# A change to a kernel

A Trainium2 kernel in raw Bass. Each change is traced through the code before it is run; then its result is given, and at the end why.

## The inputs

From the reference program:

~~~python
kernel_name = 'mk_seq_preln_d1_jaxref_r4_6bef95'
~~~

The reference program's inputs, by name, type and shape:

~~~text
L0_attn_x: float32 [16, 512, 256]
L0_attn_Wq: float32 [256, 256]
L0_attn_bq: float32 [256]
L0_attn_Wk: float32 [256, 256]
L0_attn_bk: float32 [256]
L0_attn_Wv: float32 [256, 256]
L0_attn_bv: float32 [256]
L0_attn_Wo: float32 [256, 256]
L0_attn_bo: float32 [256]
L0_attn_J_attn: float32 [16, 16, 16]
L0_attn_lambda_attn: float32 []
L0_ffn_ln_scale: float32 [256]
L0_ffn_ln_bias: float32 [256]
L0_ffn_gate_w: float32 [8, 256]
L0_ffn_Wg: float32 [8, 256, 512]
L0_ffn_Wu: float32 [8, 256, 512]
L0_ffn_Wd: float32 [8, 512, 256]
L0_ffn_sWg: float32 [256, 512]
L0_ffn_sWu: float32 [256, 512]
L0_ffn_sWd: float32 [512, 256]
~~~

## The kernel

This version passes the check below. Parts that the changes do not touch are left out, as marked.

~~~python
import concourse.bass as bass
from concourse import mybir
from contextlib import ExitStack
F32 = mybir.dt.float32
F32R = mybir.dt.float32r
BF16 = mybir.dt.bfloat16
I32 = mybir.dt.int32
ALU = mybir.AluOpType
ACT = mybir.ActivationFunctionType
AX = mybir.AxisListType
P = 128
NB, S, D = 16, 512, 256
H, HD = 16, 16
KT = D // P
TT = S // P
NT = NB * TT
HG = 4
G = H // HG
PG = P // HD
NE, INTER = 8, 512
IT = INTER // P
EPS = 1e-5
MASK = -1e30
NSLOT = 2 * NT + NE - 1
ZR = 3
# ... lines 26 to 28 left out
MROW = STACK
LOADS = 16 * 12
PROLOGUE, TAIL = -1, NB
SHARED_FIRST = 9
class Batch:
    def __init__(self, i, off):
        self.i, self.off = i, off
        self.v = off if isinstance(i, int) and i == 0 else i * 2 + off
        self.par = off % 2
        self.fixed = isinstance(i, int)
    def plus(self, k):
        return Batch(self.i, self.off + k)
    def half(self):
        return self.off // 2 if self.fixed else self.i + self.off // 2
    def at_least(self, n):
        return (not self.fixed) or self.off >= n
    def at_most(self, n):
        return (not self.fixed) or self.off <= n
# ... lines 47 to 76 left out
    for at, (step, pl, kind, j, rel) in enumerate(PIECES):
# ... lines 78 to 90 left out
def build(nc, x, wqT, bq, wkT, bk, wvT, bv, woT, bo, J, lam, lns, lnb, gwT, Wg, Wu, Wd, sWg, sWu, sWd, out):
# ... lines 92 to 94 left out
    x1_d = nc.dram_tensor("x1_d", [NB, P, TT, D], F32, kind="Internal").ap()
    ys_d = nc.dram_tensor("ys_d", [NT, P, D], F32, kind="Internal").ap()
# ... lines 97 to 99 left out
    with top:
        def sbt(ctx, name, shape, dt=F32):
            return ctx.enter_context(nc.sbuf_tensor(name, shape, dt))
# ... lines 103 to 106 left out
        xs_zeroed = top.enter_context(nc.semaphore("xs_zeroed"))
# ... lines 108 to 110 left out
        with ExitStack() as c:
            moe_stages(nc, c, sbt, lns, lnb, gwT, Wg, Wu, Wd, sWg, sWu, sWd, out,
                       x1_d, ys_d, xs_d, yo_d, ident, ones, mv2, eps)
def attention_stage(nc, ctx, sbt, x_v, wqT, bq, wkT, bk, wvT, bv, woT, bo, J, lam,
                    k_parts, q_parts, x1_d, xs_d, ident, ones, mv2, eps, xs_zeroed):
    def sb(name, shape, dt=F32):
        return sbt(ctx, name, shape, dt)
    def sem(name):
        return ctx.enter_context(nc.semaphore(name))
    wq = sb("wq", [P, KT, D])
    wk = sb("wk", [P, KT, D])
    wv = sb("wv", [P, KT, D])
    wo = sb("wo", [P, KT, D])
    bq_c = sb("bq_c", [P, 2])
    bk_c = sb("bk_c", [P, 2])
    bv_b = sb("bv_b", [P, D])
    bo_b = sb("bo_b", [P, D])
    lam_b = sb("lam_b", [P, 1])
    jb = sb("jb", [P, 2, P])
    ident_bf = sb("ident_bf", [P, P], BF16)
    mask_bf = sb("mask_bf", [P, P], BF16)
    mv1 = sb("mv1", [P, NT, 2])
    rstd1 = sb("rstd1", [P, NT])
# ... lines 134 to 153 stand in the diff
            for r in range(4):
                sp.dma_start(xs1[:, r], x_v[r]).then_inc(s_x[r], 16)
            with sp.Fori(1, NB // 4) as i:
                for r in range(4):
                    sp.wait_ge(s_st, (i - 1) * 16 + 4 * r + 4)
                    sp.nop(nofuse=True)
                    sp.dma_start(xs1[:, r], x_v[bass.ds(i * 4 + r, 1)].rearrange("o p t d -> (o p) t d")).then_inc(s_x[r], 16)
            sp.wait_ge(s_w, 16 * 11)
            sp.nop(nofuse=True)
            sp.wait_ge(s_j, 16 * H)
            sp.nop(nofuse=True)
        @block.scalar
        def _(act):
            for t, src in ((wq, wqT), (wk, wkT), (wv, wvT), (wo, woT)):
                act.dma_start(t[:], src.rearrange("(k p) n -> p k n", p=P)).then_inc(s_w, 16)
            for g in range(2):
                for t, src in ((bq_c, bq), (bk_c, bk)):
                    act.dma_start(t[:, g:g + 1], src[g * P:(g + 1) * P].rearrange("(p o) -> p o", o=1)).then_inc(s_w, 16)
            act.dma_start(bv_b[:], bv.rearrange("(o n) -> o n", o=1).to_broadcast([P, D])).then_inc(s_w, 16)
            act.dma_start(bo_b[:], bo.rearrange("(o n) -> o n", o=1).to_broadcast([P, D])).then_inc(s_w, 16)
            act.dma_start(lam_b[:], lam.rearrange("(o n) -> o n", o=1).to_broadcast([P, 1])).then_inc(s_w, 16)
            act.wait_ge(s_jz, 1)
            for h in range(H):
                r = (h % PG) * HD
                act.dma_start(jb[r:r + HD, h // PG, r:r + HD], J[h]).then_inc(s_j, 16)
            act.wait_ge(s_ep, 1)
            act.wait_ge(s_cp, NB)
            nc.scalar.activation(rstd1[:], mv1[:, :, 1], ACT.Sqrt, bias=eps[:, 0:1]).then_inc(s_sq, 1)
        @block.gpsimd
        def _(pool):
            nc.gpsimd.memset(jb[:], 0.0).then_inc(s_jz, 1)
            nc.gpsimd.memset(zrows[:], 0.0)
            nc.gpsimd.memset(ident[:], 0.0).then_inc(s_id0, 1)
            nc.gpsimd.memset(ident_bf[:], 0.0).then_inc(s_id0, 1)
            nc.gpsimd.memset(mask_bf[:], 0.0).then_inc(s_id0, 1)
            nc.gpsimd.memset(ones[:], 1.0).then_inc(s_id0, 1)
            pool.wait_ge(s_id0, 4)
            for t in (ident, ident_bf):
                nc.gpsimd.affine_select(out=t[:], in_=t[:], compare_op=ALU.not_equal, fill=1.0, base=0,
                                        pattern=[[-1, P]], channel_multiplier=1).then_inc(s_id, 1)
            nc.gpsimd.affine_select(out=mask_bf[:], in_=mask_bf[:], compare_op=ALU.is_ge, fill=MASK, base=0,
                                    pattern=[[-1, P]], channel_multiplier=1).then_inc(s_id, 1)
            pool.wait_ge(s_w, 16 * 11)
            pool.wait_ge(s_j, 16 * H)
            nc.gpsimd.tensor_scalar(jb[:], jb[:], lam_b[:, 0:1], None, ALU.mult).then_inc(s_id, 1)
        @block.vector
        def _(dve):
            nc.vector.memset(eps[:], EPS).then_inc(s_ep, 1)
            def stats(i, r, first):
                dve.wait_ge(s_x[r], i * 16 + 16 if not first else 16)
# ... lines 204 to 242 left out
    ps_rows = [ctx.enter_context(nc.psum_tensor(f"ps_rows{r}", [P, S], F32)) for r in range(2)]
    ps_cols = [ctx.enter_context(nc.psum_tensor(f"ps_cols{r}", [P, 2, S], F32)) for r in range(2)]
    ps_o = ctx.enter_context(nc.psum_tensor("ps_o", [P, S], F32))
    ps_m = ctx.enter_context(nc.psum_tensor("ps_m", [P, S], F32))
# ... lines 247 to 283 left out
    def _(pe):
        def piece(b, n, place):
            for kind, j, d, before in pieces_at(b, n, place):
                if before:
                    pe.wait_ge(taken[before[0]], count(*before))
                if kind == "xt":
                    pe.wait_ge(xn_ready, d.v + 1)
                    for t in range(TT):
                        mm = nc.tensor.transpose(ps_m[:, t * P:(t + 1) * P], xn[:, t, j * P:(j + 1) * P], ident[:])
                elif kind in ("k", "q"):
                    pe.wait_ge(taken["xt"], count("xt", 1, d))
                    w = wk if kind == "k" else wq
                    for k in range(KT):
                        mm = nc.tensor.matmul(ps_m[:], w[:, k, j * P:(j + 1) * P], xT[:, k], start=k == 0, stop=k == KT - 1)
                elif kind == "qj":
                    pe.wait_ge(kth_done, d.v * 4 + 3 + j)
                    mm = nc.tensor.matmul(ps_m[:], jb[:, j], th[:, j], start=True, stop=True)
                elif kind == "v":
                    for tt in range(2):
                        t = 2 * j + tt
                        for k in range(KT):
                            mm = nc.tensor.matmul(ps_m[:, tt * D:(tt + 1) * D], xT[:, k, t * P:(t + 1) * P], wv[:, k],
                                                  start=k == 0, stop=k == KT - 1)
                elif kind == "mt":
                    pe.wait_ge(nm_ready, d.v * G + j + 1)
                    for t in range(TT):
                        mm = nc.tensor.transpose(ps_m[:, t * P:(t + 1) * P], nm[:, t].bitcast(F32), ident[:])
                elif kind == "ot":
                    pe.wait_ge(o_taken, d.v * G + j + 1)
                    for t in range(TT):
                        mm = nc.tensor.transpose(ps_m[:, t * P:(t + 1) * P], osb[:, t * P:(t + 1) * P], ident[:])
                elif kind == "ont":
                    pe.wait_ge(taken["ot"], count("ot", G - 1, d))
                    for t in range(TT):
                        mm = nc.tensor.transpose(ps_m[:, t * P:(t + 1) * P], on[:, d.par, t, j * P:(j + 1) * P], ident[:])
                elif kind == "out":
                    pe.wait_ge(taken["ont"], count("ont", 1, d))
                    for tt in range(2):
                        t = 2 * j + tt
                        for k in range(KT):
                            mm = nc.tensor.matmul(ps_m[:, tt * D:(tt + 1) * D], onT[:, k, t * P:(t + 1) * P], wo[:, k],
                                                  start=k == 0, stop=k == KT - 1)
                mm.then_inc(ready[kind], 1)
        def rows(b, n, h):
# ... lines 328 to 339 left out
            bank = ps_rows[h % 2]
# ... lines 341 to 344 left out
        def cols(b, n, pair):
# ... lines 346 to 350 left out
            for e in range(2):
                hh = slot(b, g) + 2 * pair + e
                mm = nc.tensor.matmul(ps_cols[pair][:, e, jt * P:S], ks[0:MROW + 2, hh, jt * P:(jt + 1) * P],
                                      qs[0:MROW + 2, hh, jt * P:S], start=True, stop=True)
            mm.then_inc(cols_ready, 1)
        def pv(b, n):
# ... lines 357 to 362 left out
            for h in range(HG):
                mm = nc.tensor.matmul(ps_o[2 * HD * h:2 * HD * (h + 1), jt * P:S], vt[:, b.par, jt, g * HG + h],
# ... lines 365 to 450 left out
    def _(dve):
# ... lines 452 to 517 left out
        def statistics(d, t):
# ... lines 519 to 521 left out
            if t == TT - 1:
# ... lines 523 to 528 left out
                at = d.v * TT
# ... lines 530 to 585 left out
    def _(sp):
# ... lines 587 to 643 left out
        def batch(b):
            for n in range(STEPS):
# ... lines 646 to 668 left out
                if n in (9, 10, 11) and b.at_least(0) and b.at_most(NB - 2):
                    at = b.v * ZR + n - 9
# ... lines 671 to 686 left out
def moe_stages(nc, ctx, sbt, lns, lnb, gwT, Wg, Wu, Wd, sWg, sWu, sWd, out,
               x1_d, ys_d, xs_d, yo_d, ident, ones, mv2, eps):
    pos = sbt(ctx, "pos", [P, NT, 2], I32)
    wgt = [sbt(ctx, f"wgt{r}", [P, NT]) for r in range(2)]
    slot_e = sbt(ctx, "slot_e", [1, NSLOT], I32)
    rstd2 = sbt(ctx, "rstd2", [P, NT])
    shared_weights = (sWg, sWu, sWd)
    with ExitStack() as c:
        xall = sbt(c, "xall", [P, NT, D])
# ... lines 696 to 710 left out
def gate_stage(nc, ctx, sbt, lns, lnb, gwT, x1_d, ident, mv2, eps, rstd2, rr, logits, gws, gwb):
    def sb(name, shape, dt=F32):
        return sbt(ctx, name, shape, dt)
    def sem(name):
        return ctx.enter_context(nc.semaphore(name))
    RING = 4
# ... lines 717 to 722 left out
    ps_t = [ctx.enter_context(nc.psum_tensor(f"ps_gt{r}", [P, S], F32)) for r in range(4)]
    ps_l = [ctx.enter_context(nc.psum_tensor(f"ps_gl{r}", [P, TT, NE], F32)) for r in range(2)]
    w_loaded = sem("wg_loaded")
# ... lines 726 to 742 left out
        for t, src in ((gw, gwT),):
# ... lines 744 to 756 left out
    def _(pe):
        def step(i, r):
# ... lines 759 to 761 left out
            for k in range(KT):
                bank = KT * (r % 2) + k
                if later or r >= 2:
                    pe.wait_ge(turned_taken, (b - 2) * KT + k + 1)
                for t in range(TT):
                    mm = nc.tensor.transpose(ps_t[bank][:, t * P:(t + 1) * P], x1[:, r, t, k * P:(k + 1) * P], ident[:])
                mm.then_inc(turned, 1)
            if later or r >= 1:
                products(b - 1, (r - 1) % 2, later or r >= 3)
        def products(b, par, later):
# ... lines 772 to 774 left out
            for t in range(TT):
                for k in range(KT):
                    mm = nc.tensor.matmul(ps_l[par][:, t], xT[:, par, k, t * P:(t + 1) * P], gws[:, k],
                                          start=k == 0, stop=k == KT - 1)
            mm.then_inc(lg_ready, 1)
# ... lines 780 to 783 left out
    def _(act):
        nc.scalar.activation(rstd2[:], mv2[:, :, 1], ACT.Sqrt, bias=eps[:, 0:1]).then_inc(root, 1)
        def step(i, r):
            b = i * RING + r
            for k in range(KT):
                act.wait_ge(turned, b * KT + k + 1)
                if not isinstance(i, int) or r >= 2:
                    act.wait_ge(lg_ready, b - 1)
                nc.scalar.activation(xT[:, r % 2, k], ps_t[KT * (r % 2) + k][:], ACT.Copy).then_inc(turned_taken, 1)
# ... lines 793 to 796 left out
    def _(dve):
        dve.wait_ge(w_loaded, 16 * 5)
        for k in range(KT):
            nc.vector.tensor_scalar(gwb[:, k], gw[:, k], bi[:, k:k + 1], None, ALU.mult)
            nc.vector.tensor_scalar(gws[:, k], gw[:, k], sc[:, k:k + 1], None, ALU.mult).then_inc(gw_ready, 1)
        dve.wait_ge(root, 1)
        nc.vector.reciprocal(rstd2[:], rstd2[:]).then_inc(rs_ready, 1)
        dve.wait_ge(rs_ready, 1)
        nc.vector.tensor_tensor(v3[:], mv2[:, :, 1], rstd2[:], ALU.mult).then_inc(rs_ready, 1)
        dve.wait_ge(rs_ready, 2)
        nc.vector.tensor_tensor(v3[:], v3[:], rstd2[:], ALU.mult).then_inc(rs_ready, 1)
        def step(i, r):
            b = i * RING + r
            dve.wait_ge(lg_ready, b + 1)
            o = logits[:, b * TT:(b + 1) * TT] if isinstance(i, int) else logits[:, bass.ds(b * TT, TT)]
            nc.vector.tensor_copy(o, ps_l[r % 2][:]).then_inc(lg_taken, 1)
        over_fours(dve, step)
        dve.wait_ge(root, 2)
# ... lines 815 to 820 stand in the diff
            return sbt(ctx, name + tag, shape, dt)
        def sem(name):
# ... lines 823 to 850 stand in the diff
    def has(self, s):
        return s.at_least(0) and s.at_most(self.count - 1)
# ... lines 853 to 860 stand in the diff
        if s.at_least(2):
            eng.wait_ge(self.y_taken, (s.v - 1) * 2)
            eng.nop(nofuse=True)
        eng.dma_start(self.x1[:, s.par], self.batch_of(self.x1_d, s)).then_inc(self.x1_loaded[s.par], 16)
    def store(self, eng, s):
        if not self.has(s):
            return
        ys_v = self.ys_d.rearrange("(c t) p d -> c p t d", t=TT)
        for j in range(2):
# ... lines 870 to 875 stand in the diff
        nc = self.nc
# ... lines 877 to 909 stand in the diff
            self.gate_up(pe, s, 0)
        if self.has(s.plus(-1)):
            self.down(pe, s.plus(-1))
        if self.has(s):
            for i in range(1, IT):
                self.gate_up(pe, s, i)
                if i == 2:
                    self.transposes(pe, s.plus(1))
    def copies(self, act, s):
        if not self.has(s):
            return
        for k in range(KT):
# ... lines 922 to 928 stand in the diff
        for i in range(IT):
            act.wait_ge(self.g_ready, s.v * IT + i + 1)
# ... lines 931 to 938 stand in the diff
        dve.wait_ge(self.x1_loaded[s.par], (s.half() + 1) * 16)
        if s.at_least(2):
            dve.wait_ge(self.xt_ready, (s.v - 1) * KT)
        for t in range(TT):
            at = (s.v + self.base) * TT + t
            if s.fixed:
                m, rs = self.mv2[:, at, 0:1], self.rstd2[:, at:at + 1]
            else:
                m, rs = self.mv2[:, bass.ds(at, 1), 0], self.rstd2[:, bass.ds(at, 1)]
            a = self.nc.vector.tensor_scalar(self.x2[:, s.par, t], self.x1[:, s.par, t], m, rs, ALU.subtract, ALU.mult)
        a.then_inc(self.x2_ready, 1)
# ... lines 950 to 957 stand in the diff
            if s.at_least(1):
                dve.wait_ge(self.y_stored[j], s.v * 16)
# ... lines 960 to 969 stand in the diff
    step(Batch(0, 0))
    step(Batch(0, 1))
    with eng.Fori(0, pairs) as i:
        step(Batch(i, 2))
        step(Batch(i, 3))
    for s in range(2 + 2 * pairs, 2 + 2 * pairs + tail):
        step(Batch(0, s))
def route_stage(nc, ctx, sbt, x1_d, xall, ones, mv2, rr, logits, gws, gwb, pos, wgt, slot_e):
    def sb(name, shape, dt=F32):
        return sbt(ctx, name, shape, dt)
    def sem(name):
        return ctx.enter_context(nc.semaphore(name))
    lower = sb("lower", [P, P])
    sgb = sb("sgb", [P, 2, NE])
    a = sb("ra", [P, NT, NE])
    b = sb("rb", [P, NT, NE])
    prob = sb("prob", [P, NT, NE])
    oh = [sb(f"oh{r}", [P, NT, NE]) for r in range(2)]
    rank = sb("rank", [P, NT, NE])
    m1 = sb("m1", [P, NT])
    m2 = sb("m2", [P, NT])
    cc = sb("cc", [P, NT])
    desc = sb("desc", [P, NE])
    one64 = sb("one64", [P, NT])
# ... lines 994 to 1000 left out
    ps_s = ctx.enter_context(nc.psum_tensor("ps_s", [P, 2, NE], F32))
# ... lines 1002 to 1016 left out
    def _(pe):
        for c, w in enumerate((gws, gwb)):
            for k in range(KT):
                mm = nc.tensor.matmul(ps_s[:, c], ones[:], w[:, k], start=k == 0, stop=k == KT - 1)
# ... lines 1021 to 1049 left out
    def _(dve):
# ... lines 1051 to 1059 left out
        def tt(o, x, y, op):
# ... lines 1061 to 1090 left out
        tt(rank[:], oh[0][:], oh[1][:], ALU.add).then_inc(chosen, 1)
# ... lines 1092 to 1102 left out
        then(nc.vector.tensor_scalar(tot[:], tot[:], float(P), None, ALU.mult))
        then(nc.vector.tensor_tensor_scan(incl[:], one64[:, 0:NE], tot[:], 0.0, ALU.mult, ALU.add))
        then(tt(base[:], incl[:], tot[:], ALU.subtract))
        then(tt(rank[:], rank[:], over_t(base[:]), ALU.add))
        for r in range(2):
            then(tt(a[:], rank[:], oh[r][:], ALU.mult))
            then(nc.vector.tensor_reduce(cc[:], a[:], AX.X, ALU.add))
            nc.vector.tensor_copy(pos[:, :, r], cc[:]).then_inc(pos_ready, 1)
            dve.wait_ge(pos_ready, r + 1)
        then(tt(cmp_[:], start[:].unsqueeze(2).to_broadcast([1, NSLOT, NE]),
                incl[0:1].unsqueeze(1).to_broadcast([1, NSLOT, NE]), ALU.is_ge))
        then(nc.vector.tensor_reduce(cnt[:], cmp_[:], AX.X, ALU.add))
        then(nc.vector.tensor_scalar(slot_e[:], cnt[:], float(NE - 1), None, ALU.min))
def scatter_stage(nc, ctx, sbt, shared_weights, x1_d, xall, ys_d, xs_d, ident, mv2, rstd2, pos):
    FIRST, RING = SHARED_FIRST, 4
    idx = [sbt(ctx, f"idx{q}", [P, 2], I32) for q in range(RING)]
    row = [sbt(ctx, f"row{q}", [P, D]) for q in range(RING)]
    staged = ctx.enter_context(nc.semaphore("staged"))
    normed = ctx.enter_context(nc.semaphore("normed"))
    scattered = [ctx.enter_context(nc.semaphore(f"scattered{q}")) for q in range(RING)]
    se = SharedExpert(nc, ctx, sbt, "_1", 0, FIRST, shared_weights, x1_d, ys_d, ident, mv2, rstd2)
    block = ctx.enter_context(nc.Block())
    def rounds(eng, step):
        over_rounds(eng, (FIRST - 3) // 2, FIRST - 1 - (FIRST - 3) // 2 * 2, step)
# ... lines 1127 to 1134 stand in the diff
                se.load(sp, s.plus(1))
        rounds(sp, step)
        for j in range(2):
            sp.wait_ge(se.y_stored[j], FIRST * 16)
# ... lines 1139 to 1160 stand in the diff
                    norm_tile(s, 2 * i)
                    norm_tile(s, 2 * i + 1)
                se.vector_unit(dve, s, i)
        rounds(dve, step)
    @block.gpsimd
    def _(pool):
        def stage(t, q, n):
# ... lines 1168 to 1179 stand in the diff
                                             row[q][:], None).then_inc(scattered[q], 16)
        stage(0, 0, None)
        for q in range(1, RING):
            stage(q, q, None)
            scatter(q - 1)
        with pool.Fori(1, NT // RING) as i:
# ... lines 1186 to 1192 stand in the diff
def expert_stage(nc, ctx, sbt, Wg, Wu, Wd, xs_d, yo_d, ident, slot_e):
    def sb(name, shape, dt=F32):
        return sbt(ctx, name, shape, dt)
    def sem(name):
        return ctx.enter_context(nc.semaphore(name))
    GU = KT * INTER
    w_hi = sb("w_hi", [P, NE, 3, GU], F32R)
    w_lo = sb("w_lo", [P, NE, 3, GU], BF16)
    w_in = sb("w_in", [P, 3, GU])
    xr = sb("xr", [P, 2, D])
# ... lines 1203 to 1205 left out
    sg = sb("sg_e", [P, 2, INTER])
    h = sb("h_e", [P, 2, INTER])
    h_hi = sb("h_hi", [P, 2, IT, P], F32R)
    h_lo = sb("h_lo", [P, 2, IT, P], F32R)
    h_bf = sb("h_bf", [P, 2, IT, P], BF16)
    y = sb("y_e", [P, 2, D])
    ps_x = ctx.enter_context(nc.psum_tensor("ps_x", [P, KT, P], F32))
# ... lines 1213 to 1219 stand in the diff
    w0_hi = sem("w0_hi")
    p_hi = sem("p_hi")
    x_loaded = [sem(f"xe_loaded{r}") for r in range(2)]
    tx_ready = sem("tx_ready")
    xh_ready = sem("xh_ready")
    xb_ready = sem("xb_ready")
# ... lines 1226 to 1229 left out
    h_ready = sem("he_ready")
# ... lines 1231 to 1234 left out
    y_ready = sem("ye_ready")
    y_taken = sem("ye_taken")
# ... lines 1237 to 1240 left out
    def over_slots(eng, step):
        for s in range(3):
            step(Batch(0, s))
        with eng.Fori(0, (NSLOT - 5) // 2) as i:
# ... lines 1245 to 1253 left out
    def _(sp):
        for r in range(2):
            sp.dma_start(xr[:, r], xs_v[r]).then_inc(x_loaded[r], 16)
        def step(s):
# ... lines 1258 to 1261 left out
            if exists(s.plus(-2)):
                d = s.plus(-2)
                sp.wait_ge(y_taken, d.v + 1)
# ... lines 1265 to 1270 left out
    def _(pool):
        def load(e):
            for m, src in enumerate((Wg, Wu, Wd)):
                pool.dma_start(w_in[:, m].rearrange("p (k n) -> p k n", k=KT if m < 2 else IT),
                               src[e].rearrange("(k p) n -> p k n", p=P)).then_inc(w_loaded, 16)
        load(0)
        for e in range(1, NE):
            pool.wait_ge(w_ready, e * PARTS)
            load(e)
            pool.wait_ge(w_loaded, (e + 1) * 3 * 16)
            for m in range(3):
                nc.gpsimd.tensor_copy(w_hi[:, e, m], w_in[:, m]).then_inc(p_hi, 1)
# ... lines 1283 to 1287 left out
    def _(pe):
        def expert(s):
            at = slot_e[0:1, s.off:s.off + 1] if s.fixed else slot_e[0:1, bass.ds(s.v, 1)]
            return pe.value_load(at, min_val=0, max_val=NE - 1)
        def product(bank, n, hi, lo, bf, m, e, ready, count):
            width = GU // n
            w = [t[:, bass.ds(e, 1), m].rearrange("p o n -> p (o n)") for t in (w_hi, w_lo)]
            for at, (part, side) in enumerate(((hi, 0), (bf, 1), (lo, 0))):
                if ready:
                    pe.wait_ge(ready[at], count)
                for k in range(n):
                    mm = nc.tensor.matmul(bank, part[:, k], w[side][:, k * width:(k + 1) * width],
                                          start=at == 0 and k == 0, stop=at == 2 and k == n - 1)
            return mm
        def turn_rows(s):
            pe.wait_ge(x_loaded[s.par], (s.half() + 1) * 16)
            if s.at_least(1):
                for taken_by in (xh_ready, xl_ready):
                    pe.wait_ge(taken_by, s.v)
            for k in range(KT):
                mm = nc.tensor.transpose(ps_x[:, k], xr[:, s.par, k * P:(k + 1) * P], ident[:])
            mm.then_inc(tx_ready, 1)
        def gate(s, e):
# ... lines 1311 to 1313 left out
            product(ps_g[:], KT, x_hi[:, s.par], x_lo[:, s.par], x_bf[:, s.par], 0, e,
                    (xh_ready, xb_ready, xl_ready), s.v + 1).then_inc(g_ready, 1)
        def up(s, e):
            if s.at_least(1):
                pe.wait_ge(h_ready, s.v)
            product(ps_u[:], KT, x_hi[:, s.par], x_lo[:, s.par], x_bf[:, s.par], 1, e, None, 0).then_inc(u_ready, 1)
        def turn_hidden(s):
            pe.wait_ge(h_ready, s.v + 1)
            if s.at_least(1):
                for taken_by in (hh_ready, hl_ready):
                    pe.wait_ge(taken_by, s.v)
            for k in range(IT):
                mm = nc.tensor.transpose(ps_h[:, k], h[:, s.par, k * P:(k + 1) * P], ident[:])
# ... lines 1327 to 1335 stand in the diff
                e = expert(s)
                gate(s, e)
            if exists(s.plus(-1)):
# ... lines 1339 to 1348 stand in the diff
    def _(act):
        def take_rows(s):
            act.wait_ge(tx_ready, s.v + 1)
            if s.at_least(2):
                act.wait_ge(u_ready, s.v - 1)
            nc.scalar.activation(x_hi[:, s.par], ps_x[:], ACT.Copy).then_inc(xh_ready, 1)
            act.wait_ge(xh_ready, s.v + 1)
            nc.scalar.activation(x_bf[:, s.par], x_hi[:, s.par].bitcast(F32), ACT.Copy).then_inc(xb_ready, 1)
        def step(s):
            if exists(s):
                act.wait_ge(g_ready, s.v + 1)
                if s.at_least(2):
                    act.wait_ge(h_ready, s.v - 1)
                nc.scalar.activation(sg[:, s.par], ps_g[:], ACT.Silu).then_inc(sg_ready, 1)
            if exists(s.plus(-1)):
                d = s.plus(-1)
                act.wait_ge(th_ready, d.v + 1)
                if d.at_least(2):
                    act.wait_ge(y_ready, d.v - 1)
                nc.scalar.activation(h_hi[:, d.par], ps_h[:], ACT.Copy).then_inc(hh_ready, 1)
                act.wait_ge(hh_ready, d.v + 1)
                nc.scalar.activation(h_bf[:, d.par], h_hi[:, d.par].bitcast(F32), ACT.Copy).then_inc(hb_ready, 1)
            if s.at_most(NSLOT - 2):
                take_rows(s.plus(1))
        act.wait_ge(w_loaded, 3 * 16)
        for m in range(3):
            nc.scalar.activation(w_hi[:, 0, m], w_in[:, m], ACT.Copy).then_inc(w0_hi, 1)
        take_rows(Batch(0, 0))
        over_slots(act, step)
    @block.vector
    def _(dve):
        def take_rows(s):
            dve.wait_ge(xh_ready, s.v + 1)
            if s.at_least(2):
                dve.wait_ge(u_ready, s.v - 1)
            nc.vector.tensor_tensor(x_lo[:, s.par], ps_x[:], x_hi[:, s.par].bitcast(F32), ALU.subtract).then_inc(xl_ready, 1)
        def step(s):
            if exists(s.plus(-1)):
                d = s.plus(-1)
                dve.wait_ge(hh_ready, d.v + 1)
                if d.at_least(2):
                    dve.wait_ge(y_ready, d.v - 1)
                nc.vector.tensor_tensor(h_lo[:, d.par], ps_h[:], h_hi[:, d.par].bitcast(F32), ALU.subtract).then_inc(hl_ready, 1)
            if exists(s.plus(-2)):
                d = s.plus(-2)
# ... lines 1394 to 1408 stand in the diff
        take_rows(Batch(0, 0))
        over_slots(dve, step)
def combine_stage(nc, ctx, sbt, shared_weights, x1_d, yo_d, ys_d, out, ident, mv2, rstd2, pos, wgt):
    def sem(name):
        return ctx.enter_context(nc.semaphore(name))
    BASE = SHARED_FIRST
    ROUNDS = NB // 2
    acc = sbt(ctx, "acc", [P, 2, 2 * TT, D])
    yr = [[sbt(ctx, f"yr{q}{r}", [P, D]) for r in range(2)] for q in range(TT)]
# ... lines 1418 to 1420 left out
    staged = sem("ix_staged")
# ... lines 1422 to 1424 left out
    se = SharedExpert(nc, ctx, sbt, "_2", BASE, NB - BASE, shared_weights, x1_d, ys_d, ident, mv2, rstd2)
# ... lines 1426 to 1428 left out
    def round_of(view, s):
        return view[s.off] if s.fixed else view[bass.ds(s.v, 1)].rearrange("o p t d -> (o p) t d")
    def rounds(eng, step):
        over_rounds(eng, ROUNDS // 2 - 2, 2, step)
    @block.sync
    def _(sp):
        def load_acc(s):
            if s.at_least(2):
                sp.wait_ge(stored[s.par], s.half() * 16)
                sp.nop(nofuse=True)
                for j in range(2):
                    sp.wait_ge(se.y_stored[j], (s.v - 1 if s.at_most(ROUNDS - 2) else NB - BASE) * 16)
# ... lines 1441 to 1448 stand in the diff
            if s.at_least(1):
                se.load(sp, s.plus(1))
            if s.at_most(ROUNDS - 3):
                load_acc(s.plus(1))
            if s.fixed and s.off == ROUNDS - 1:
                load_acc(s)
            sp.wait_ge(tile_done, (s.v + 1) * 2 * TT)
            sp.nop(nofuse=True)
            sp.dma_start(round_of(out_v, s), acc[:, s.par]).then_inc(stored[s.par], 16)
        rounds(sp, step)
        for r in range(2):
            sp.wait_ge(stored[r], ROUNDS // 2 * 16)
# ... lines 1461 to 1470 stand in the diff
    def _(pool):
        def stage(b, q):
            if b.at_least(1):
                pool.wait_ge(tile_done, b.v * TT + q - TT + 1)
            if q > 0 or b.at_least(1):
                pool.wait_ge(staged, b.v * TT + q)
            src = pos[:, b.off * TT + q] if b.fixed else pos[:, bass.ds(b.v * TT + q, 1)].rearrange("p o r -> p (o r)")
            nc.gpsimd.tensor_copy(ix[q][:], src).then_inc(staged, 1)
        def gather(q):
            for r in range(2):
                nc.gpsimd.indirect_dma_start(yr[q][r][:], None, yo_d[:, :],
                                             bass.IndirectOffsetOnAxis(ap=ix[q][:, r:r + 1], axis=0))\
                    .then_inc(gathered[q], 16)
        def step(b):
            for q in range(TT):
                stage(b, q)
                if not (b.fixed and b.off == 0 and q == 0):
                    gather((q - 1) % TT)
        over_rounds(pool, NB // 2 - 1, 0, step)
        pool.wait_ge(staged, NT)
        gather(TT - 1)
    @block.vector
    def _(dve):
        def add_tile(s, c):
            b, q = s.v * 2 + c // TT, c % TT
            dve.wait_ge(gathered[q], b * 32 + 32)
            at = b * TT + q
            k = slice(at, at + 1) if s.fixed else bass.ds(at, 1)
            nc.vector.scalar_tensor_tensor(out=acc[:, s.par, c], in0=yr[q][0][:], scalar=wgt[0][:, k],
                                           in1=acc[:, s.par, c], op0=ALU.mult, op1=ALU.add).then_inc(half_done, 1)
            dve.wait_ge(half_done, at + 1)
            nc.vector.scalar_tensor_tensor(out=acc[:, s.par, c], in0=yr[q][1][:], scalar=wgt[1][:, k],
# ... lines 1503 to 1508 stand in the diff
                if i == 0:
                    dve.wait_ge(acc_loaded[s.par], (s.half() + 1) * 16)
                add_tile(s, 2 * i)
                add_tile(s, 2 * i + 1)
        rounds(dve, step)
# ... lines 1514 to 1537 left out
~~~

## The check

Each version is built for the chip and then run in the instruction-level simulator with its race detector on. The run must end, and the outputs must be finite and agree with the reference within bounds. A version can fail by a data race, a semaphore race, a deadlock, NaN or inf, wrong values, a read of memory that it has not written, or a refusal by the build. The simulator fills memory that was never written with NaN and refuses most reads of bytes that still belong to an earlier tile. The race detector takes semaphore waits and drains, with what follows from them, as order. Queue order serves between TensorE's matmuls and transposes, except in the row-tile case below; on another engine it does not order a compute instruction's write after an earlier compute instruction's read, whatever the distance. It also counts as data races, when nothing orders them, two engines on one PSUM bank and 32-partition quadrant, reads included; two matmuls from different row tiles of one tiling mode into one bank and quadrant; and two Pool instructions in which different Q7 cores both read or both write the same 16 partitions, the cores being counted from each operand's start partition. A wait on an engine's compute instruction covers its earlier compute instructions. Most reads of SBUF or PSUM bytes last written under another tensor's name are refused, padding included.

## Change 1, to the kernel above

~~~diff
--- before.py
+++ after.py
@@ -134,20 +134,20 @@
     st1 = sb("st1", [P, 2, TT, 6])
     zrows = sb("zrows", [P, ZR * D])
     pace_v = sb("pace_v", [1, 1])
-    with ExitStack() as c1:
+    with nc.cleanup_on_exit(), ExitStack() as c1:
         mvt = sbt(c1, "mvt", [P, 2, TT, 2])
         xs1 = sbt(c1, "xs1", [P, 4, TT, D])
-        s_w = c1.enter_context(nc.semaphore("s_w"))
-        s_j = c1.enter_context(nc.semaphore("s_j"))
-        s_x = [c1.enter_context(nc.semaphore(f"s_x{r}")) for r in range(4)]
-        s_jz = c1.enter_context(nc.semaphore("s_jz"))
-        s_id0 = c1.enter_context(nc.semaphore("s_id0"))
-        s_id = c1.enter_context(nc.semaphore("s_id"))
-        s_st = c1.enter_context(nc.semaphore("s_st"))
-        s_ag = c1.enter_context(nc.semaphore("s_ag"))
-        s_cp = c1.enter_context(nc.semaphore("s_cp"))
-        s_ep = c1.enter_context(nc.semaphore("s_ep"))
-        s_sq = c1.enter_context(nc.semaphore("s_sq"))
+        s_w = nc.alloc_semaphore("s_w")
+        s_j = nc.alloc_semaphore("s_j")
+        s_x = [nc.alloc_semaphore(f"s_x{r}") for r in range(4)]
+        s_jz = nc.alloc_semaphore("s_jz")
+        s_id0 = nc.alloc_semaphore("s_id0")
+        s_id = nc.alloc_semaphore("s_id")
+        s_st = nc.alloc_semaphore("s_st")
+        s_ag = nc.alloc_semaphore("s_ag")
+        s_cp = nc.alloc_semaphore("s_cp")
+        s_ep = nc.alloc_semaphore("s_ep")
+        s_sq = nc.alloc_semaphore("s_sq")
         block = c1.enter_context(nc.Block())
         @block.sync
         def _(sp):
@@ -815,6 +815,7 @@
         nc.vector.reciprocal(rr[:], rr[:]).then_inc(rs_ready, 1)
         dve.wait_ge(rs_ready, 4)
         nc.vector.tensor_tensor(rr[:], rr[:], rstd2[:], ALU.mult)
+PART_PAIRS = ((0, 0), (0, 1), (1, 0))
 class SharedExpert:
     def __init__(self, nc, ctx, sbt, tag, base, count, weights, x1_d, ys_d, ident, mv2, rstd2):
         def sb(name, shape, dt=F32):
@@ -823,28 +824,35 @@
             return ctx.enter_context(nc.semaphore(name + tag))
         self.nc, self.base, self.count, self.weights = nc, base, count, weights
         self.x1_d, self.ys_d, self.ident, self.mv2, self.rstd2 = x1_d, ys_d, ident, mv2, rstd2
-        self.wg = sb("swg", [P, KT, INTER])
-        self.wu = sb("swu", [P, KT, INTER])
-        self.wd = sb("swd", [P, IT, D])
+        self.w_in = sb("sw_in", [P, KT * INTER])
+        self.wg = sb("swg", [P, 2, KT, INTER], F32R)
+        self.wu = sb("swu", [P, 2, KT, INTER], F32R)
+        self.wd = sb("swd", [P, 2, IT, D], F32R)
         self.x1 = sb("x1s", [P, 2, TT, D])
         self.x2 = sb("x2n", [P, 2, TT, D])
-        self.x2T = sb("x2T", [P, 2, KT, S])
+        self.x2T = sb("x2T", [P, 2, 2, KT, S], F32R)
         self.sg = sb("sg", [P, 2, S])
-        self.hT = sb("hT", [P, 2, IT, S])
+        self.h = sb("h", [P, 2, S])
+        self.hT = sb("hT", [P, 2, 2, IT, S], F32R)
         self.ysb = sb("ysb", [P, 2, 2, D])
         self.ps_t = [ctx.enter_context(nc.psum_tensor(f"ps_t{r}" + tag, [P, S], F32)) for r in range(2)]
         self.ps_g = [ctx.enter_context(nc.psum_tensor(f"ps_g{r}" + tag, [P, S], F32)) for r in range(2)]
         self.ps_u = [ctx.enter_context(nc.psum_tensor(f"ps_u{r}" + tag, [P, S], F32)) for r in range(2)]
         self.ps_y = [ctx.enter_context(nc.psum_tensor(f"ps_y{r}" + tag, [P, 2, D], F32)) for r in range(2)]
         self.w_loaded = sem("w_loaded")
+        self.w_hi = sem("w_hi")
+        self.w_lo = sem("w_lo")
         self.x1_loaded = [sem(f"x1_loaded{r}") for r in range(2)]
         self.x2_ready = sem("x2_ready")
         self.xt_ready = sem("xt_ready")
-        self.xt_taken = sem("xt_taken")
+        self.xt_hi = sem("xt_hi")
+        self.xt_lo = sem("xt_lo")
         self.g_ready = sem("g_ready")
         self.u_ready = sem("u_ready")
         self.sg_ready = sem("sg_ready")
         self.h_ready = sem("h_ready")
+        self.h_hi = sem("h_hi")
+        self.h_lo = sem("h_lo")
         self.y_ready = sem("y_ready")
         self.y_taken = sem("y_taken")
         self.y_stored = [sem(f"y_stored{r}") for r in range(2)]
@@ -853,8 +861,11 @@
     def batch_of(self, view, s):
         return view[self.base + s.off] if s.fixed else view[bass.ds(s.v + self.base, 1)].rearrange("o p t d -> (o p) t d")
     def load_weights(self, eng):
-        for t, src in zip((self.wg, self.wu, self.wd), self.weights):
-            eng.dma_start(t[:], src.rearrange("(k p) n -> p k n", p=P)).then_inc(self.w_loaded, 16)
+        for m, (k, src) in enumerate(zip((KT, KT, IT), self.weights)):
+            if m:
+                eng.wait_ge(self.w_lo, m)
+            eng.dma_start(self.w_in[:].rearrange("p (k n) -> p k n", k=k), src.rearrange("(k p) n -> p k n", p=P))\
+                .then_inc(self.w_loaded, 16)
     def load(self, eng, s):
         if not self.has(s):
             return
@@ -870,6 +881,15 @@
             eng.wait_ge(self.y_taken, s.v * 2 + j + 1)
             eng.nop(nofuse=True)
             eng.dma_start(self.batch_of(ys_v, s)[:, 2 * j:2 * j + 2], self.ysb[:, j]).then_inc(self.y_stored[j], 16)
+    def split_weights_hi(self, act):
+        for m, w in enumerate((self.wg, self.wu, self.wd)):
+            act.wait_ge(self.w_loaded, (m + 1) * 16)
+            self.nc.scalar.activation(w[:, 0].rearrange("p k n -> p (k n)"), self.w_in[:], ACT.Copy).then_inc(self.w_hi, 1)
+    def split_weights_lo(self, dve):
+        for m, w in enumerate((self.wg, self.wu, self.wd)):
+            dve.wait_ge(self.w_hi, m + 1)
+            hi, lo = (w[:, c].rearrange("p k n -> p (k n)") for c in range(2))
+            self.nc.vector.tensor_tensor(lo, self.w_in[:], hi.bitcast(F32), ALU.subtract).then_inc(self.w_lo, 1)
     def transposes(self, pe, s):
         if not self.has(s):
             return
@@ -877,33 +897,35 @@
         pe.wait_ge(self.x2_ready, s.v + 1)
         for k in range(KT):
             if s.at_least(1):
-                pe.wait_ge(self.xt_taken, (s.v - 1) * KT + k + 1)
+                pe.wait_ge(self.xt_lo, (s.v - 1) * KT + k + 1)
             for t in range(TT):
                 mm = nc.tensor.transpose(self.ps_t[k][:, t * P:(t + 1) * P], self.x2[:, s.par, t, k * P:(k + 1) * P], self.ident[:])
             mm.then_inc(self.xt_ready, 1)
     def gate_up(self, pe, s, i):
         nc = self.nc
         if i == 0:
-            pe.wait_ge(self.xt_taken, (s.v + 1) * KT)
+            pe.wait_ge(self.xt_lo, (s.v + 1) * KT)
         for w, bank, freed, done in ((self.wg, self.ps_g, self.sg_ready, self.g_ready),
                                      (self.wu, self.ps_u, self.h_ready, self.u_ready)):
             if i >= 2 or s.at_least(1):
                 pe.wait_ge(freed, s.v * IT + i - 1)
-            for k in range(KT):
-                mm = nc.tensor.matmul(bank[i % 2][:], w[:, k, i * P:(i + 1) * P], self.x2T[:, s.par, k],
-                                      start=k == 0, stop=k == KT - 1)
+            for at, (wp, xp) in enumerate(PART_PAIRS):
+                for k in range(KT):
+                    mm = nc.tensor.matmul(bank[i % 2][:], w[:, wp, k, i * P:(i + 1) * P], self.x2T[:, s.par, xp, k],
+                                          start=at == 0 and k == 0, stop=at == 2 and k == KT - 1)
             mm.then_inc(done, 1)
     def down(self, pe, s):
         nc = self.nc
-        pe.wait_ge(self.h_ready, s.v * IT + IT)
+        pe.wait_ge(self.h_lo, s.v * IT + IT)
         for j in range(2):
             if s.at_least(1):
                 pe.wait_ge(self.y_taken, s.v * 2 + j - 1)
             for tt in range(2):
                 t = 2 * j + tt
-                for i in range(IT):
-                    mm = nc.tensor.matmul(self.ps_y[j][:, tt], self.hT[:, s.par, i, t * P:(t + 1) * P], self.wd[:, i],
-                                          start=i == 0, stop=i == IT - 1)
+                for at, (hp, wp) in enumerate(PART_PAIRS):
+                    for i in range(IT):
+                        mm = nc.tensor.matmul(self.ps_y[j][:, tt], self.hT[:, s.par, hp, i, t * P:(t + 1) * P], self.wd[:, wp, i],
+                                              start=at == 0 and i == 0, stop=at == 2 and i == IT - 1)
             mm.then_inc(self.y_ready, 1)
     def tensor_round(self, pe, s):
         if self.has(s):
@@ -922,7 +944,7 @@
             act.wait_ge(self.xt_ready, s.v * KT + k + 1)
             if s.at_least(2):
                 act.wait_ge(self.u_ready, (s.v - 1) * IT)
-            self.nc.scalar.activation(self.x2T[:, s.par, k], self.ps_t[k][:], ACT.Copy).then_inc(self.xt_taken, 1)
+            self.nc.scalar.activation(self.x2T[:, s.par, 0, k], self.ps_t[k][:], ACT.Copy).then_inc(self.xt_hi, 1)
     def scalar_round(self, act, s):
         if not self.has(s):
             return
@@ -931,8 +953,16 @@
             if i >= 2 or s.at_least(1):
                 act.wait_ge(self.h_ready, s.v * IT + i - 1)
             self.nc.scalar.activation(self.sg[:, i % 2], self.ps_g[i % 2][:], ACT.Silu).then_inc(self.sg_ready, 1)
+            if i:
+                self.upper(act, s, i - 1)
             if i == 2:
                 self.copies(act, s.plus(1))
+        self.upper(act, s, IT - 1)
+    def upper(self, act, s, i):
+        act.wait_ge(self.h_ready, s.v * IT + i + 1)
+        if s.at_least(2):
+            act.wait_ge(self.y_ready, (s.v - 1) * 2)
+        self.nc.scalar.activation(self.hT[:, s.par, 0, i], self.h[:, i % 2], ACT.Copy).then_inc(self.h_hi, 1)
     def norm(self, dve, s):
         if not self.has(s):
             return
@@ -950,8 +980,21 @@
     def product(self, dve, s, i):
         dve.wait_ge(self.u_ready, s.v * IT + i + 1)
         dve.wait_ge(self.sg_ready, s.v * IT + i + 1)
-        self.nc.vector.tensor_tensor(self.hT[:, s.par, i], self.sg[:, i % 2], self.ps_u[i % 2][:], ALU.mult)\
+        if i >= 2 or s.at_least(1):
+            dve.wait_ge(self.h_lo, s.v * IT + i - 1)
+        self.nc.vector.tensor_tensor(self.h[:, i % 2], self.sg[:, i % 2], self.ps_u[i % 2][:], ALU.mult)\
             .then_inc(self.h_ready, 1)
+    def lower(self, dve, s, i):
+        dve.wait_ge(self.h_hi, s.v * IT + i + 1)
+        self.nc.vector.tensor_tensor(self.hT[:, s.par, 1, i], self.h[:, i % 2], self.hT[:, s.par, 0, i].bitcast(F32), ALU.subtract)\
+            .then_inc(self.h_lo, 1)
+    def lower_rows(self, dve, s):
+        if not self.has(s):
+            return
+        for k in range(KT):
+            dve.wait_ge(self.xt_hi, s.v * KT + k + 1)
+            self.nc.vector.tensor_tensor(self.x2T[:, s.par, 1, k], self.ps_t[k][:], self.x2T[:, s.par, 0, k].bitcast(F32),
+                                         ALU.subtract).then_inc(self.xt_lo, 1)
     def outputs(self, dve, s):
         for j in range(2):
             dve.wait_ge(self.y_ready, s.v * 2 + j + 1)
@@ -960,10 +1003,16 @@
             self.nc.vector.tensor_tensor(self.ysb[:, j], self.ps_y[j][:], self.x1[:, s.par, 2 * j:2 * j + 2], ALU.add)\
                 .then_inc(self.y_taken, 1)
     def vector_unit(self, dve, s, i):
+        if i == 0 and self.has(s.plus(-1)):
+            self.lower(dve, s.plus(-1), IT - 1)
         if self.has(s):
             self.product(dve, s, i)
+        if i and self.has(s):
+            self.lower(dve, s, i - 1)
         if i == 0 and self.has(s.plus(-1)):
             self.outputs(dve, s.plus(-1))
+        if i == 2 and self.has(s):
+            self.lower_rows(dve, s.plus(1))
         if i == 1 and s.at_least(1):
             self.norm(dve, s.plus(1))
 def over_rounds(eng, pairs, tail, step):
@@ -1127,8 +1176,8 @@
     @block.sync
     def _(sp):
         se.load(sp, Batch(0, 0))
+        se.load(sp, Batch(0, 1))
         se.load_weights(sp)
-        se.load(sp, Batch(0, 1))
         def step(s):
             se.store(sp, s.plus(-1))
             if s.at_least(1):
@@ -1139,22 +1188,27 @@
     @block.tensor
     def _(pe):
         se.transposes(pe, Batch(0, 0))
-        pe.wait_ge(se.w_loaded, 3 * 16)
+        pe.wait_ge(se.w_lo, 3)
         rounds(pe, lambda s: se.tensor_round(pe, s))
     @block.scalar
     def _(act):
+        se.split_weights_hi(act)
         se.copies(act, Batch(0, 0))
         rounds(act, lambda s: se.scalar_round(act, s))
     @block.vector
     def _(dve):
         se.norm(dve, Batch(0, 0))
         se.norm(dve, Batch(0, 1))
+        se.split_weights_lo(dve)
+        se.lower_rows(dve, Batch(0, 0))
         def norm_tile(s, c):
             at = s.v * 2 * TT + c
             k = slice(at, at + 1) if s.fixed else bass.ds(at, 1)
             tile = xall[:, at] if s.fixed else xall[:, k].rearrange("p o e -> p (o e)")
             mean = mv2[:, at, 0:1] if s.fixed else mv2[:, k, 0]
-            nc.vector.tensor_scalar(tile, tile, mean, rstd2[:, k], ALU.subtract, ALU.mult).then_inc(normed, 1)
+            if s.at_least(1) or c >= RING:
+                dve.wait_ge(scattered[c % RING], (s.v * 2 * TT // RING + c // RING if s.fixed else s.v * (2 * TT // RING) + c // RING) * 32)
+            nc.vector.tensor_scalar(row[c % RING][:], tile, mean, rstd2[:, k], ALU.subtract, ALU.mult).then_inc(normed, 1)
         def step(s):
             for i in range(IT):
                 if s.at_most(NB // 2 - 1):
@@ -1168,12 +1222,10 @@
             if n is not None:
                 pool.wait_ge(scattered[q], n * 32)
             if n is not None or q > 0:
-                pool.wait_ge(staged, t * 2)
-            k = slice(t, t + 1) if isinstance(t, int) else bass.ds(t, 1)
-            one = (lambda ap: ap[:, t]) if isinstance(t, int) else (lambda ap: ap[:, k].rearrange("p o e -> p (o e)"))
-            nc.gpsimd.tensor_copy(idx[q][:], one(pos)).then_inc(staged, 1)
-            pool.wait_ge(normed, t + 1)
-            nc.gpsimd.tensor_copy(row[q][:], one(xall)).then_inc(staged, 1)
+                pool.wait_ge(normed, t)
+                pool.wait_ge(staged, t)
+            one = pos[:, t] if isinstance(t, int) else pos[:, bass.ds(t, 1)].rearrange("p o e -> p (o e)")
+            nc.gpsimd.tensor_copy(idx[q][:], one).then_inc(staged, 1)
         def scatter(q):
             for r in range(2):
                 nc.gpsimd.indirect_dma_start(xs_d[:, :], bass.IndirectOffsetOnAxis(ap=idx[q][:, r:r + 1], axis=0),
@@ -1186,7 +1238,8 @@
             for q in range(RING):
                 stage(i * RING + q, q, i)
                 scatter((q - 1) % RING)
-        pool.wait_ge(staged, NT * 2)
+        pool.wait_ge(normed, NT)
+        pool.wait_ge(staged, NT)
         scatter(RING - 1)
         for q in range(RING):
             pool.wait_ge(scattered[q], NT // RING * 32)
@@ -1213,7 +1266,7 @@
     ps_g = ctx.enter_context(nc.psum_tensor("ps_ge", [P, INTER], F32))
     ps_u = ctx.enter_context(nc.psum_tensor("ps_ue", [P, INTER], F32))
     ps_h = ctx.enter_context(nc.psum_tensor("ps_h", [P, IT, P], F32))
-    ps_y = ctx.enter_context(nc.psum_tensor("ps_ye", [P, D], F32))
+    ps_y = [ctx.enter_context(nc.psum_tensor(f"ps_ye{r}", [P, D], F32)) for r in range(2)]
     PARTS = 6
     w_loaded = sem("we_loaded")
     w_ready = sem("we_ready")
@@ -1327,9 +1380,9 @@
             mm.then_inc(th_ready, 1)
         def down(s):
             e = expert(s)
-            if s.at_least(1):
-                pe.wait_ge(y_taken, s.v)
-            product(ps_y[:], IT, h_hi[:, s.par], h_lo[:, s.par], h_bf[:, s.par], 2, e,
+            if s.at_least(2):
+                pe.wait_ge(y_taken, s.v - 1)
+            product(ps_y[s.par][:], IT, h_hi[:, s.par], h_lo[:, s.par], h_bf[:, s.par], 2, e,
                     (hh_ready, hb_ready, hl_ready), s.v + 1).then_inc(y_ready, 1)
         def step(s):
             if exists(s):
@@ -1339,10 +1392,10 @@
                 turn_hidden(s.plus(-1))
             if exists(s.plus(-2)):
                 down(s.plus(-2))
+            if s.at_most(NSLOT - 2):
+                turn_rows(s.plus(1))
             if exists(s):
                 up(s, e)
-            if s.at_most(NSLOT - 2):
-                turn_rows(s.plus(1))
         turn_rows(Batch(0, 0))
         over_slots(pe, step)
     @block.scalar
@@ -1394,15 +1447,15 @@
                 dve.wait_ge(y_ready, d.v + 1)
                 if d.at_least(2):
                     dve.wait_ge(y_stored[d.par], d.half() * 16)
-                nc.vector.tensor_copy(y[:, d.par], ps_y[:]).then_inc(y_taken, 1)
+                nc.vector.tensor_copy(y[:, d.par], ps_y[d.par][:]).then_inc(y_taken, 1)
+            if s.at_most(NSLOT - 2):
+                take_rows(s.plus(1))
             if exists(s):
                 dve.wait_ge(u_ready, s.v + 1)
                 dve.wait_ge(sg_ready, s.v + 1)
                 if s.at_least(2):
                     dve.wait_ge(th_ready, s.v - 1)
                 nc.vector.tensor_tensor(h[:, s.par], sg[:, s.par], ps_u[:], ALU.mult).then_inc(h_ready, 1)
-            if s.at_most(NSLOT - 2):
-                take_rows(s.plus(1))
         for m in range(3):
             dve.wait_ge(w0_hi, m + 1)
             nc.vector.tensor_tensor(w_lo[:, 0, m], w_in[:, m], w_hi[:, 0, m].bitcast(F32), ALU.subtract).then_inc(w_ready, 2)
@@ -1441,8 +1494,8 @@
                     sp.nop(nofuse=True)
             sp.dma_start(acc[:, s.par], round_of(ys_v, s)).then_inc(acc_loaded[s.par], 16)
         se.load(sp, Batch(0, 0))
+        se.load(sp, Batch(0, 1))
         se.load_weights(sp)
-        se.load(sp, Batch(0, 1))
         load_acc(Batch(0, 0))
         def step(s):
             se.store(sp, s.plus(-1))
@@ -1461,10 +1514,11 @@
     @block.tensor
     def _(pe):
         se.transposes(pe, Batch(0, 0))
-        pe.wait_ge(se.w_loaded, 3 * 16)
+        pe.wait_ge(se.w_lo, 3)
         rounds(pe, lambda s: se.tensor_round(pe, s))
     @block.scalar
     def _(act):
+        se.split_weights_hi(act)
         se.copies(act, Batch(0, 0))
         rounds(act, lambda s: se.scalar_round(act, s))
     @block.gpsimd
@@ -1503,6 +1557,8 @@
                                            in1=acc[:, s.par, c], op0=ALU.mult, op1=ALU.add).then_inc(tile_done, 1)
         se.norm(dve, Batch(0, 0))
         se.norm(dve, Batch(0, 1))
+        se.split_weights_lo(dve)
+        se.lower_rows(dve, Batch(0, 0))
         def step(s):
             for i in range(IT):
                 se.vector_unit(dve, s, i)
~~~

### Trace

1. The hunks in order.
 - Attention prologue: 14 semaphores (`s_w` … `s_sq`) come from `nc.alloc_semaphore` under `nc.cleanup_on_exit()`.
 - `SharedExpert`: `w_in`, two-part F32R `wg/wu/wd/x2T/hT`, a new `h`, semaphores `w_hi, w_lo, xt_hi, xt_lo, h_hi, h_lo`, three-pair products.
 - `load_weights`, `split_weights_hi/lo`, `transposes`, `gate_up`, `down`, `copies`, `upper`, `lower`, `lower_rows` and `vector_unit` are new or reworked.
 - Scatter: x1 loads go ahead of weights; DVE writes `row` directly; Pool stages only `idx`.
 - Expert: `ps_y` becomes two tensors, and `turn_rows`/`take_rows` move earlier.
 - Combine: same load reorder and weight splits.

2. Prologue semaphores. Does a count or name change? `s_w` still gets 4+4+3 = 11 DMAs, and waits ask 16*11; `s_j` gets 16. The `with` exits `c1` first, hence the Block, and then the cleanup. Nothing printed after the block uses these names. What the cleanup emits is not printed, so it stays a residual risk without a printed fault.

3. Space. Per partition, `SharedExpert` holds w_in 4, weights 24, x1 8, x2 8, x2T 16, sg 4, h 4, hT 32, ysb 4: 104 KiB. Scatter adds xall 64 and row 4, so 172 KiB plus a few KiB of small tensors. The Trainium skill gives about 208 KiB usable, which leaves wide margin. PSUM is unchanged there: eight banks.

4. Weight load. Can `w_in` be overwritten early, or the chain stall? SP loads x1 for batches 0 and 1, then weight 0; weight 1 waits `w_lo` 1, weight 2 waits `w_lo` 2. ACT waits `w_loaded` 16, writes `w[:, 0]`, `w_hi`=1. DVE waits `w_hi` 1, reads `w_in`, `w_lo`=1. So `w_lo` m covers both readers. DVE first runs `norm(0)` and `norm(1)`, both of whose x1 loads precede the weights on SP: no cycle. Both views are 1024 wide (2*512 and 4*256). Operands are SBUF, and F32R outputs from ACT and DVE match the form in `expert_stage`. PE waits `w_lo` 3 before round 0.

5. x2T. ACT waits `xt_ready`, copies `ps_t[k]`, increments `xt_hi`; DVE waits `xt_hi`, reads the same bank, increments `xt_lo`. The two PSUM reads are ordered, and the next transpose waits `xt_lo >= (s-1)*2+k+1`. For s=2, ACT's overwrite of parity 0 waits `u_ready` 4, so batch 0's matmuls are done; PE had waited `xt_lo` before them, covering DVE's read. DVE's lower write follows `xt_hi`, hence that same wait.

6. Hidden units by hand, s=0. DVE unit 0: product 0 writes h[0], `h_ready`=1. ACT: silu 0, silu 1, upper(0) waits `h_ready` 1, `h_hi`=1. DVE unit 1: product 1, then lower(0) waits `h_hi` 1, `h_lo`=1. Unit 2: product 2 waits `h_lo` 1, which covers both readers of h[0]. ACT at i=2: silu 2 needs `h_ready` 1; upper(1) needs 2; then copies(1). PE transposes(1) follows gate_up(0,2) and needs `x2_ready` 2 from the prologue. Lower_rows(1) at the end of unit 2 then completes.
 Middle, s=3: unit 0 runs lower(2,3), needing `h_hi` 12; upper(2,3) needs `h_ready` 12 and `y_ready` 2, both earlier. Product(3,0) waits `h_lo` 11, that is lower(2,2). PE does gate_up(3,0) before down(2), which waits `h_lo` 12, already produced by DVE ahead of product(3,0). Outputs(2) come after. No circle.

7. hT reuse. upper(s) waits `y_ready >= (s-1)*2`, that is down(s-2), which had waited all of that batch's `h_lo`. The lower half inherits this through `h_hi`. Last trips: scatter runs s=0..9 with count 9, so s=9 runs lower(8,3) and outputs(8). Combine runs s=0..7 with count 7, so s=7 finishes batch 6. Loop rounds reach s=7 and s=5, so `plus(1)` is 8 and 6, inside the counts.

8. Arithmetic. Pairs hi·hi, hi·lo, lo·hi start only at `at == 0` with first k, stop at `at == 2`. In `ps_y[j]` the tt=1 start clears flags for the bank; tt=0's group is already complete and its data stays, per the Trainium skill's PSUM page. Values lose only lo·lo.

9. Scatter. Tile at = 8s+c uses slot c%4, occupancy 2s + c//4. Tile 4 waits scattered[0] 32; tile 8 (s=1,c=0) waits 64; tile 63 waits scattered[3] 15*32. Does Pool scatter before the row exists? Stage(t) waits `normed >= t` and `staged >= t`, then scatters t-1, whose row and idx those counts cover. The tail waits 64 of each. Can DVE and Pool block each other? Tile t needs scatter t-4, issued in stage t-3, which needs `normed` t-3 only. The next increment on a slot follows DVE's rewrite, so a 32-multiple cannot be met by another pair. The removed Pool copy of `row` takes no other printed wait with it.

10. Expert banks. down(s) for s>=2 waits `y_taken >= s-1`, the copy of s-2 from the same `ps_y` tensor. Could the two 1 KiB tensors share a bank? `ps_x` is 1 KiB ahead of the full-bank `ps_g`, and the gate stage's small `ps_gl` pair already serves as a ping-pong; both are consistent with separate banks. Six banks in all, which fits.

11. Expert order. turn_rows(s+1) waits `xh_ready` and `xl_ready` s+1, from the previous round, so up(s) is not needed. take_rows(s+1) waits `u_ready` s, that is up(s-1), the last reader of that parity. In round s, DVE's copy of slot s-2 needs down(s-2), which PE issues before turn_rows; then DVE's take_rows, then its product, needing up(s). Up(s) needs `h_ready` s from round s-1. The chain runs forward.

12. Weighing. No printed line gives an unordered access or a cycle. The riskiest new access is DVE's direct write to `row`, closed by `dve.wait_ge(scattered[c % RING], ...)` with Pool's `normed` wait on the other side. Remaining doubt lies in the unseen semaphore cleanup and allocator. The forecast is a pass.

Verdict before the run: it passes the check (chance of passing: 77 in 100).

### Result

The version passed the check.

## Why change 1 passed

A near version deadlocked:

~~~text
DeadlockException: Deadlock detected!
simulate(): machine quiescent with 24 timeline(s) still parked — deadlock:
  core 0 I-10009: parked on SemWait { wait: SyncWait { sync_type: semaphore, id: 195, ant_name: Some("w_loaded_1"), wait_mode: sem_ge_imm, wait_value: Some(32), wait_reg: None }, receive_overhead_ns: 8 }
  core 0 I-10213: parked on SemWait { wait: SyncWait { sync_type: semaphore, id: 199, ant_name: Some("x1_loaded1_1"), wait_mode: sem_ge_imm, wait_value: Some(16), wait_reg: None }, receive_overhead_ns: 7 }
[cut]
~~~

From that version to this one (the hunks that bear on the fault; 3 others are left out):

~~~diff
--- before.py
+++ after.py
@@ -1176,6 +1177,6 @@
     def _(sp):
         se.load(sp, Batch(0, 0))
+        se.load(sp, Batch(0, 1))
         se.load_weights(sp)
-        se.load(sp, Batch(0, 1))
         def step(s):
             se.store(sp, s.plus(-1))
@@ -1494,6 +1495,6 @@
             sp.dma_start(acc[:, s.par], round_of(ys_v, s)).then_inc(acc_loaded[s.par], 16)
         se.load(sp, Batch(0, 0))
+        se.load(sp, Batch(0, 1))
         se.load_weights(sp)
-        se.load(sp, Batch(0, 1))
         load_acc(Batch(0, 0))
         def step(s):
~~~

The easiest place to break is the first weight split, where SP fills one buffer that ACT and DVE read. SP's `load_weights` holds weight 1 behind `eng.wait_ge(self.w_lo, m)`. DVE produces `w_lo` in `split_weights_lo`, but only after `se.norm(dve, Batch(0, 0))` and `se.norm(dve, Batch(0, 1))`, and each norm waits for its x1 load. The rule comes from the code: everything DVE waits for ahead of the split must be issued by SP ahead of its own wait on `w_lo`. In this version `se.load(sp, Batch(0, 1))` stands before `se.load_weights(sp)`, so both norms can finish, `w_lo` reaches 1 and the chain runs to 3.

The near version had those two lines the other way round. Its message shows `x1_loaded1_1` parked for 16: that is DVE in the second norm, since SP had not issued that load. It also shows `w_loaded_1` parked for 32: that is ACT's second `split_weights_hi` wait, since SP had not issued weight 1. SP itself is likely parked on `w_lo` 1, closing the circle; that line is in the cut part. The suffix `_1` names the scatter stage. Combine had the same swapped order and the same DVE order, so it would likely have stopped as well (not run).

On a chip. No chip run of this version is shown, and a pass in the simulator leaves that open.

The trace in hindsight. The deciding step is 4: it sets SP's x1 loads ahead of the weights against DVE's two norms ahead of the split, and concludes there is no cycle. That is exactly the pair the near version's message stops on. Recounted and right: 14 prologue semaphores, 104 KiB for `SharedExpert`, `h_lo` 11 and 12 at s=3, rounds to s=9 and s=7, 15*32 for tile 63. Step 2 left open what `cleanup_on_exit` emits, and step 10 inferred separate banks for the two `ps_ye` tensors from other tensors, not from a printed rule of the allocator. The pass shows no fault from either in the simulator.

To carry over. When a staging buffer is reused so that a load queue must wait for a consumer engine, list what that consumer waits for before it frees the buffer, and check that the same queue issues those loads before its first wait.
